# A change to a kernel

A Trainium2 kernel in raw Bass. Each change is traced through the code before it is run; then its result is given, and at the end why.

## The inputs

The reference program's inputs, by name, type and shape:

~~~text
x: float32 [128, 128, 128]
adj: float32 [128, 128]
L0_gnn_edge_bias: float32 [128, 128]
L0_gnn_gate_weight: float32 [128, 1]
L0_gnn_bias_gate: float32 [128, 1]
L0_gnn_out_edge_bias: float32 [128, 128]
L0_gnn_out_gate_weight: float32 [128, 1]
L0_gnn_out_bias_gate: float32 [128, 1]
L0_gnn_loop_gate: float32 [128, 1]
L1_gnn_Wg0: float32 [128, 128]
L1_gnn_bg0: float32 [128]
L1_gnn_Wg1: float32 [128, 128]
L1_gnn_bg1: float32 [128]
L1_gnn_Wih: float32 [4, 512, 128]
L1_gnn_Whh: float32 [4, 512, 128]
L1_gnn_bih: float32 [4, 512]
L1_gnn_bhh: float32 [4, 512]
L2_gnn_W1: float32 [256, 128]
L2_gnn_b1: float32 [256]
L2_gnn_g1: float32 [256]
L2_gnn_be1: float32 [256]
L2_gnn_W2: float32 [128, 256]
L2_gnn_b2: float32 [128]
L2_gnn_g2: float32 [128]
L2_gnn_be2: float32 [128]
L3_gnn_W: float32 [128, 384]
~~~

## The kernel

This version passes the check below. Parts that the changes do not touch are left out, as marked.

~~~python
from contextlib import ExitStack
import concourse.bass as bass
from concourse import mybir
F32 = mybir.dt.float32
F32R = mybir.dt.float32r
ALU = mybir.AluOpType
ACT = mybir.ActivationFunctionType
AX = mybir.AxisListType.X
B, N, D = 128, 128, 128
GB = 4
S = 2
NIT = B // (GB * S)
NG = B // GB
C = GB * N
H1 = 2
NH, HD = 4, 32
EPS = 1e-5
MASKED = -3.0e38
MAXW = 4
GI, GF, GG, GO = range(4)
class Steps:
    def __init__(self, *names):
        self.at = {n: k + 1 for k, n in enumerate(names)}
        self.total = len(names)
    def done(self, it, name):
        return it * self.total + (self.total + self.at[name])
    def done_before(self, it, name):
        return it * self.total + self.at[name]
UNITS = [(1, 0, N, 0, GB // 2), (1, 0, N, GB // 2, GB // 2)]
UNITS += [(p, j, N // p, 0, GB) for p in range(2, MAXW + 1) for j in range(p)]
NU = len(UNITS)
PRE_PE = Steps("gates", "in", "out", "ax0", "xw0", "xw1", "ax1")
PRE_DVE = Steps("gates", "in", "out", "acc_in", "acc_out", "y", "stats", "aggr", "x1", "xw0", "xw1", "h_lo")
PRE_ACT = Steps("gates", "loop", "ax0", "h1", "h2")
PRE_POOL = Steps("veps", "rstd")
CELL_PE = Steps(*[f"{u}{x}" for u in range(NU) for x in ("ig", "fo")])
CELL_ACT = Steps(*[f"{u}{x}" for u in range(NU) for x in (("i", "g", "o", "t") if UNITS[u][1] == 0 else ("i", "g", "f", "o", "t"))])
CELL_DVE = Steps(*[f"{u}{x}" for u in range(NU) for x in (("c", "h") if UNITS[u][1] == 0 else ("ig", "fc", "c", "h"))])
POST_PE = Steps("hT", "agg", "w1a", "w1b")
POST_DVE = Steps("y", "stats", "aggr", "x2", "agg_hi", "bna", "bnb")
POST_ACT = Steps("agg")
POST_POOL = Steps("veps", "rstd", "agg_lo")
KEEP = Steps("keep")
MLP_PE = Steps("w1a", "w1b", "w2")
MLP_ACT = Steps("h0", "h1")
MLP_OUT = Steps("out")
MLP_DVE = Steps("hi0", "lo0", "bn")
CUT = Steps("agg")
FILL = {
# ... lines 50 to 54 left out
    10: [("post", 1, "agg"), ("pre", 0, "stats")], 11: [("post", 0, "cut"), ("pre", 1, "stats")],
    12: [("post", 1, "cut"), ("pre", 0, "x1")], 13: [("pre", 1, "x1")], 14: [("post", 0, "w1a"), ("pre", 0, "ax0")],
    15: [("post", 1, "w1a"), ("pre", 1, "ax0")], 16: [("pre", 0, "xw0")], 17: [("pre", 0, "h1"), ("pre", 1, "xw0")],
    18: [("post", 0, "w1b"), ("pre", 0, "xw1"), ("pre", 1, "h1")], 19: [("post", 1, "w1b"), ("pre", 1, "xw1")],
    20: [("pre", 0, "ax1")], 21: [("pre", 1, "ax1")],
}
SHIFT = {"pre": 1, "keep": 0, "post": -1}
IN_PE, IN_ACT = Steps("zt"), Steps("z")
IN_DVE, IN_POOL = Steps("y", "stats", "aggr", "x3"), Steps("veps", "rstd")
QKV_PE, QKV_ACT = Steps("x3t", "k", "q", "v"), Steps("x3t", "k", "q", "v")
ATT_PE = Steps("sc0", "sc1", "sc2", "pt0", "sc3", "pt1", "pv0", "pt2", "pv1", "pt3", "pv2", "pv3")
ATT_ACT = Steps("exp0", "exp1", "pt0", "exp2", "pt1", "exp3", "pt2", "pt3")
ATT_DVE = Steps("m0", "max0", "m1", "max1", "m2", "max2", "m3", "max3")
ATT_POOL = Steps("sub0", "sub1", "sub2", "sub3")
SAVE_ACT = Steps("x3k")
OUT_DVE, OUT_POOL, OUT_ACT = Steps("rec", "att", "stats", "aggr"), Steps("y", "veps", "rstd", "mr", "shift"), Steps("out")
def exists(it):
    return not isinstance(it, int) or 0 <= it < NIT
def shift(it, s, n):
    return it + (s + n) // S, (s + n) % S
def each(it, s, n, piece, *args):
    jt, js = shift(it, s, n)
    if exists(jt):
        piece(jt, js, *args)
def over(eng, body, ahead=1, first=None):
    for it in range(-ahead if first is None else first, 1):
        body(it)
    with eng.Fori(1, NIT - ahead) as it:
        body(it)
    for it in range(NIT - ahead, NIT + 1):
        body(it)
def build(nc, t, out):
    x2_dram = nc.dram_tensor("x2_dram", (N, B, D), F32, kind="Internal").ap()
    with ExitStack() as top:
        def sb(name, shape, ctx=top, dtype=F32):
            return ctx.enter_context(nc.sbuf_tensor(name, shape, dtype))
        def parts(name, shape, ctx=top):
            return [sb(f"{name}_{k}", shape, ctx, F32R) for k in ("hi", "lo")]
        def whole(part):
            return part.bitcast(F32)
        def split_matmul(pe, dst, weights, moving, start=True, stop=True):
            (w_hi, w_lo), (m_hi, m_lo) = weights, moving
            pe.matmul(dst, w_hi, m_hi, start=start, stop=False)
            pe.matmul(dst, w_lo, m_hi, start=False, stop=False)
            return pe.matmul(dst, w_hi, m_lo, start=False, stop=stop)
        def sem(name, ctx=top):
            return ctx.enter_context(nc.semaphore(name))
        def flat(ap):
            return ap.rearrange("p a b -> p (a b)")
        bank = [top.enter_context(nc.psum_tensor(f"bank{k}", [128, 512], F32)) for k in range(8)]
# ... lines 105 to 110 left out
        w3 = sb("w3", [128, 3 * D])
# ... lines 112 to 118 left out
        def settle(eng):
            eng.sem_inc(carrier, 1)
        with ExitStack() as one:
# ... lines 122 to 162 left out
            with ExitStack() as zero:
                pool_set, dve_set, dve_link, pe_set = (sem(n, zero) for n in ("pool_set", "dve_set", "dve_link", "pe_set"))
                tmp, tmp2, origin, an = (sb(n, [128, 128], zero) for n in ("tmp", "tmp2", "origin", "an"))
                with nc.Block() as block:
# ... lines 167 to 170 left out
                    CONSTS = 16 * (len(loads) + 2)
                    @block.sync
                    def _(sp):
                        for dst, src in adj_loads:
                            sp.dma_start(dst[:], src).then_inc(adj_in, 16)
                        sp.dma_start(gate_w[:], t["gate_w"]).then_inc(consts_in, 16)
                        sp.dma_start(gate_b[:, 0:2], t["gate_b"]).then_inc(consts_in, 16)
                        for dst, src in loads[:3]:
                            sp.dma_start(dst[:], src).then_inc(consts_in, 16)
                        for s in range(S):
                            load_x(sp, 0, s)
                        for dst, src in loads[3:]:
                            sp.dma_start(dst[:], src).then_inc(consts_in, 16)
                    @block.gpsimd
                    def _(pool):
                        pool.memset(ident[:], 0.0).then_inc(pool_set, 1)
                        pool.memset(minus_half[:], -0.5).then_inc(pool_set, 1)
                        pool.wait_ge(pool_set, 2)
                        pool.affine_select(out=ident[:], in_=ident[:], compare_op=ALU.not_equal, fill=1.0, base=0,
                                           pattern=[[-1, 128]], channel_multiplier=1).then_inc(pool_set, 1)
                        pool.memset(gate_b[:, 2:3], 0.0).then_inc(pool_set, 1)
                        pool.wait_ge(dve_set, 11)
                        pool.tensor_tensor(deg[:, 4:5], deg[:, 3:4], minus_half[:, 0:1], ALU.pow).then_inc(pool_set, 1)
                    @block.vector
                    def _(dve):
                        done = [0]
                        def step(ins):
                            done[0] += 1
                            ins.then_inc(dve_set, 1)
                            dve.wait_ge(dve_set, done[0])
                        dve.wait_ge(adj_in, 16 * len(adj_loads))
                        dve.wait_ge(pool_set, 3)
                        step(nc.vector.tensor_scalar(tmp[:], adjT[:], 0.0, None, ALU.is_gt))
                        step(nc.vector.scalar_tensor_tensor(tmp2[:], adjT[:], 0.0, tmp[:], ALU.min, ALU.add))
                        step(nc.vector.tensor_tensor(w_inT[:], tmp2[:], adjT[:], ALU.mult))
                        step(nc.vector.tensor_scalar(tmp[:], adj[:], 0.0, None, ALU.is_gt))
                        step(nc.vector.scalar_tensor_tensor(origin[:], adj[:], 0.0, tmp[:], ALU.min, ALU.add))
                        step(nc.vector.tensor_tensor(w_outT[:], origin[:], adjT[:], ALU.mult))
                        step(nc.vector.tensor_tensor(an[:], adj[:], ident[:], ALU.add))
                        step(nc.vector.reduce_sum(deg[:, 0:1], an[:], AX))
                        step(nc.vector.tensor_tensor(tmp[:], adjT[:], ident[:], ALU.add))
                        step(nc.vector.tensor_tensor(tmp2[:], ident[:], an[:], ALU.mult))
                        nc.vector.reduce_sum(deg[:, 1:2], tmp[:], AX)
                        nc.vector.reduce_sum(deg[:, 2:3], tmp2[:], AX).then_inc(dve_link, 1)
                        dve.wait_ge(dve_link, 1)
                        nc.vector.tensor_tensor(deg[:, 5:6], deg[:, 1:2], deg[:, 2:3], ALU.subtract).then_inc(dve_link, 1)
                        dve.wait_ge(dve_link, 2)
                        step(nc.vector.tensor_tensor(deg[:, 3:4], deg[:, 0:1], deg[:, 5:6], ALU.add))
                        step(nc.vector.tensor_scalar(mask[:], adj[:], 0.0, MASKED, ALU.is_equal, ALU.mult))
                        dve.wait_ge(consts_in, CONSTS)
                        step(nc.vector.tensor_tensor(b_cell[:], bih[:], bhh[:], ALU.add))
                        dve.wait_ge(pool_set, 5)
                        step(nc.vector.tensor_scalar(tmp[:], ident[:], deg[:, 4:5], None, ALU.mult))
                        dve.wait_ge(pe_set, 1)
                        step(nc.vector.tensor_scalar(a_hatT[:], bank[0][:, 0:128], deg[:, 4:5], None, ALU.mult))
                        dve.wait_ge(pe_set, 2)
                        step(nc.vector.tensor_copy(a_bg0[:], bank[1][:, 0:128]))
                    @block.tensor
                    def _(pe):
                        pe.wait_ge(dve_set, 14)
                        pe.matmul(bank[0][:, 0:128], an[:], tmp[:], start=True, stop=True).then_inc(pe_set, 1)
                        pe.wait_ge(consts_in, CONSTS)
                        pe.matmul(bank[1][:, 0:128], bg0[:], adjT[:], start=True, stop=True).then_inc(pe_set, 1)
            split_set = sem("split_set", one)
            x2_out = [sem(f"x2_out{s}", one) for s in range(S)]
# ... lines 236 to 240 left out
            PB = [bank[0], bank[1]]
            QB = [bank[2], bank[3]]
            PT, QT = [tile[0], tile[1]], [tile[2], tile[3]]
            GATE = [[bank[4], bank[5]], [bank[6], bank[7]]]
            weight_loads = [(wihT, t["wihT"]), (whhT, t["whhT"]), (w1T, t["w1T"]), (w2T, t["w2T"]), (w3, t["w3"])]
            def body_of(unit, piece):
                def body(it):
                    def fill(k):
# ... lines 249 to 259 left out
            with nc.Block() as block:
                @block.sync
                def _(sp):
                    for s in range(S):
                        sp.sem_inc(x2_out[s], 16)
                        sp.sem_inc(agg_out[s], 16)
                    def body(it):
                        if exists(it - 1):
                            for s in range(S):
                                sp.wait_ge(post_dve[s], POST_DVE.done(it - 1, "x2"))
                                settle(sp)
                                sp.dma_start(x2_dram[:, group(it - 1, s), :], x2[s][:]).then_inc(x2_out[s], 16)
                                sp.wait_ge(post_act[s], POST_ACT.done(it - 1, "agg"))
                                settle(sp)
                                sp.dma_start(agg_all[:, group(it - 1, s), :], agg[s][:]).then_inc(agg_out[s], 16)
                        if exists(it + 2):
                            for s in range(S):
                                sp.wait_ge(pre_dve[s], PRE_DVE.done_before(it + 2, "y"))
                                settle(sp)
                                sp.wait_ge(pre_pe[s], PRE_PE.done_before(it + 2, "gates"))
                                settle(sp)
                                load_x(sp, it + 2, s)
                    for dst, src in weight_loads:
                        sp.dma_start(dst[:], src).then_inc(weights_in, 16)
                    for it in (-1, 0):
                        body(it)
                    with sp.Fori(1, NIT - 2) as it:
                        body(it)
                    for it in (NIT - 2, NIT - 1, NIT):
                        body(it)
                    for s in range(S):
                        sp.wait_ge(agg_out[s], 16 * NIT + 16)
                        sp.wait_ge(x2_out[s], 16 * NIT + 16)
# ... lines 293 to 445 left out
                def _(dve):
# ... lines 447 to 527 left out
                    def post(it, s, name):
# ... lines 529 to 556 left out
                        elif name in ("w1a", "w1b"):
# ... lines 558 to 560 left out
                            dve.bn_stats(stats.rearrange("p a b -> p (a b)"), QB[s][:]).then_inc(post_dve[s], 1)
                    def piece(stage, it, s, name):
                        if stage != "keep":
                            (pre if stage == "pre" else post)(it, s, name)
                    over(dve, body_of(cell, piece))
                @block.gpsimd
                def _(pool):
                    for s in range(S):
                        pool.sem_inc(pre_pool[s], PRE_POOL.total)
                        pool.sem_inc(keep_pool[s], KEEP.total)
                        pool.sem_inc(post_pool[s], POST_POOL.total)
                    def rstd(r, mv, done, steps, it):
                        settle(pool)
                        pool.tensor_scalar(r[:], mv[:, :, 1], EPS, None, ALU.add).then_inc(done, 1)
                        pool.wait_ge(done, steps.done(it, "veps"))
                        pool.tensor_tensor(r[:], r[:], minus_half[:], ALU.pow).then_inc(done, 1)
                    def piece(stage, it, s, name):
                        if name == "cut":
                            pool.wait_ge(post_dve[s], POST_DVE.done(it, "agg_hi"))
                            pool.tensor_tensor(aggs[s][1][:], agg[s][:], whole(aggs[s][0][:]), ALU.subtract).then_inc(post_pool[s], 1)
                        elif stage == "pre" and name == "stats":
                            pool.wait_ge(pre_dve[s], PRE_DVE.done(it, "aggr"))
                            rstd(ln_r[s], ln_mv[s], pre_pool[s], PRE_POOL, it)
                        elif name == "stats":
                            pool.wait_ge(post_dve[s], POST_DVE.done(it, "aggr"))
                            rstd(post_r[s], post_mv[s], post_pool[s], POST_POOL, it)
                        elif name == "keep":
                            pool.wait_ge(post_dve[s], POST_DVE.done_before(it, "y"))
                            settle(pool)
                            pool.wait_ge(pre_dve[s], PRE_DVE.done(it, "x1"))
                            settle(pool)
                            pool.tensor_copy(x1k[s][:], x1[s][:]).then_inc(keep_pool[s], 1)
                    body = body_of(lambda it, s, u, inside: inside(), piece)
                    body(-1)
                    pool.wait_ge(weights_in, 16 * len(weight_loads))
                    for k, (w, (hi, lo)) in enumerate(((wihT[:, 0, :], wih1s), (w1T[:], w1s))):
                        pool.tensor_copy(hi[:], w).then_inc(split_set, 1)
                        pool.wait_ge(split_set, 2 * k + 1)
                        pool.tensor_tensor(lo[:], w, whole(hi[:]), ALU.subtract).then_inc(split_set, 1)
                    over(pool, body, first=0)
        bn1_mv = sb("bn1_mv", [128, H1, 2])
# ... lines 602 to 605 left out
        def bn_dve(dve, s_dve, s_pool, n, stats, mv, b, g, be, scale, shift):
            count = [0]
            def step(ins):
                ins.then_inc(s_dve, 1)
                count[0] += 1
                dve.wait_ge(s_dve, count[0])
            for k in range(n):
                step(dve.bn_aggr(mv[k], stats[k]))
            mean_ap = bn_mean(mv, n)
            step(dve.tensor_tensor(bn_tmp[:, 0:n], mean_ap, b, ALU.add))
            step(dve.tensor_tensor(bn_tmp[:, n:2 * n], b, bn_tmp[:, 0:n], ALU.subtract))
            dve.wait_ge(s_pool, 2)
            step(dve.tensor_tensor(scale, scale, g, ALU.mult))
            step(dve.tensor_tensor(bn_tmp[:, 0:n], bn_tmp[:, n:2 * n], scale, ALU.mult))
            step(dve.tensor_tensor(shift, bn_tmp[:, 0:n], be, ALU.add))
            return count[0]
        def bn_mean(mv, n):
            return bn1_mv[:, :, 0] if n == H1 else bn2_mv[:, 0:1]
        def bn_pool(pool, s_dve, s_pool, n, var, scale):
            pool.wait_ge(s_dve, n)
            pool.tensor_scalar(scale, var, EPS, None, ALU.add).then_inc(s_pool, 1)
            pool.wait_ge(s_pool, 1)
            pool.tensor_tensor(scale, scale, minus_half[:, 0:n], ALU.pow).then_inc(s_pool, 1)
        with ExitStack() as two:
# ... lines 630 to 648 left out
            with nc.Block() as block:
                @block.gpsimd
                def _(pool):
                    for s in range(S):
                        pool.sem_inc(cut_pool[s], CUT.total)
                    pool.wait_ge(w_hi_done, 1)
                    pool.tensor_tensor(w2s[1][:], w2T[:, 0, :], whole(w2s[0][:]), ALU.subtract).then_inc(w_lo_done, 1)
                    def agg_lo(it, s):
                        pool.wait_ge(cut_dve[s], CUT.done(it, "agg"))
                        settle(pool)
                        pool.tensor_tensor(aggs[s][1][:], cols(it, s), whole(aggs[s][0][:]), ALU.subtract).then_inc(cut_pool[s], 1)
                    def group(it, s):
                        each(it, s, 2, agg_lo)
                    body = groups(group)
                    body(-1)
                    bn_pool(pool, bn1_dve, bn1_pool, H1, bn1_mv[:, :, 1], bn1_scale[:])
                    over(pool, body, first=0)
                @block.tensor
                def _(pe):
                    for s in range(S):
                        pe.sem_inc(mlp_pe[s], MLP_PE.total)
                    pe.wait_ge(w_lo_done, 1)
                    def first(it, s):
                        for h in range(H1):
                            pe.wait_ge(mlp_act[s], MLP_ACT.done_before(it, f"h{h}"))
                            pe.wait_ge(cut_pool[s], CUT.done(it, "agg"))
                            split_matmul(pe, W1B[s][h][:], [w[:, h * 128:(h + 1) * 128] for w in w1s],
                                         [flat(a[:]) for a in aggs[s]]).then_inc(mlp_pe[s], 1)
                    def second(it, s):
                        pe.wait_ge(mlp_out[s], MLP_OUT.done_before(it, "out"))
                        pe.wait_ge(mlp_dve[s], MLP_DVE.done_before(it, "bn"))
                        pe.wait_ge(mlp_dve[s], MLP_DVE.done(it, "lo0"))
                        split_matmul(pe, W2B[s][:], [w[:] for w in w2s], [h[:] for h in hids[s]], stop=False)
                        pe.wait_ge(mlp_act[s], MLP_ACT.done(it, "h1"))
                        pe.matmul(W2B[s][:], w2T[:, 1, :], hid1[s][:, 1, :], start=False, stop=True).then_inc(mlp_pe[s], 1)
                    def group(it, s):
                        each(it, s, -1, second)
                        each(it, s, 1, first)
                    over(pe, groups(group))
                @block.scalar
                def _(act):
                    for s in range(S):
                        act.sem_inc(mlp_act[s], MLP_ACT.total)
                        act.sem_inc(mlp_out[s], MLP_OUT.total)
                    act.activation(w2s[0][:], w2T[:, 0, :], ACT.Copy).then_inc(w_hi_done, 1)
                    act.wait_ge(bn1_dve, BN1_DONE)
                    def hidden(it, s):
                        for h, name in enumerate(("w1a", "w1b")):
                            if h:
                                act.wait_ge(mlp_pe[s], MLP_PE.done_before(it, "w2"))
                            else:
                                act.wait_ge(mlp_dve[s], MLP_DVE.done_before(it, "lo0"))
                            settle(act)
                            act.wait_ge(mlp_pe[s], MLP_PE.done(it, name))
                            act.activation(hid1[s][:, h, :], W1B[s][h][:], ACT.Relu, bias=bn1_shift[:, h:h + 1],
                                           scale=bn1_scale[:, h:h + 1]).then_inc(mlp_act[s], 1)
                    def output(it, s):
                        act.wait_ge(mlp_dve[s], MLP_DVE.done(it, "bn"))
                        settle(act)
                        act.activation(cols(it, s), W2B[s][:].rearrange("p (b n) -> p b n", b=GB),
                                       ACT.Copy).then_inc(mlp_out[s], 1)
                    def group(it, s):
                        each(it, s, 0, hidden)
                        each(it, s, -2, output)
                    over(act, groups(group))
                @block.vector
                def _(dve):
                    for s in range(S):
                        dve.sem_inc(mlp_dve[s], MLP_DVE.total)
                        dve.sem_inc(cut_dve[s], CUT.total)
                    def agg_hi(it, s):
                        dve.wait_ge(mlp_pe[s], MLP_PE.done_before(it, "w1b"))
                        settle(dve)
                        dve.tensor_copy(aggs[s][0][:], cols(it, s)).then_inc(cut_dve[s], 1)
                    def half0(it, s):
                        dve.wait_ge(mlp_act[s], MLP_ACT.done(it, "h0"))
                        dve.wait_ge(mlp_pe[s], MLP_PE.done_before(it, "w2"))
                        dve.tensor_copy(hids[s][0][:], hid1[s][:, 0, :]).then_inc(mlp_dve[s], 1)
                        dve.wait_ge(mlp_dve[s], MLP_DVE.done(it, "hi0"))
                        dve.tensor_tensor(hids[s][1][:], hid1[s][:, 0, :], whole(hids[s][0][:]),
                                          ALU.subtract).then_inc(mlp_dve[s], 1)
                    def stats(it, s):
                        dve.wait_ge(mlp_pe[s], MLP_PE.done(it, "w2"))
                        settle(dve)
                        dve.bn_stats(bn2_stats[:, bass.ds(it * S + s, 1), :].rearrange("p a b -> p (a b)"),
                                     W2B[s][:]).then_inc(mlp_dve[s], 1)
                    def group(it, s):
                        each(it, s, -2, stats)
                        each(it, s, 2, agg_hi)
                        each(it, s, 0, half0)
                    body = groups(group)
                    body(-1)
                    n = bn_dve(dve, bn1_dve, bn1_pool, H1, [bn1_stats[:, h, :, :].rearrange("p a b -> p (a b)") for h in range(H1)],
                               [bn1_mv[:, h, :] for h in range(H1)], bn1_par[:, 0, :], bn1_par[:, 1, :], bn1_par[:, 2, :],
                               bn1_scale[:], bn1_shift[:])
                    assert n == BN1_DONE
                    over(dve, body, first=0)
        with ExitStack() as three:
            def sb3(name, shape):
                return sb(name, shape, three)
            bn2_dve, bn2_pool = sem("bn2_dve", three), sem("bn2_pool", three)
            fixed_set = sem("fixed_set", three)
            x2_in, out_done = ([sem(f"{n}{s}", three) for s in range(S)] for n in ("x2_in", "out_done"))
            in_pe, in_act, in_dve, in_pool, qkv_pe, qkv_act, att_pe, att_act, att_dve, att_pool, save_act, out_dve, out_pool, out_act = (
                [sem(f"{n}{s}", three) for s in range(S)]
                for n in ("in_pe", "in_act", "in_dve", "in_pool", "qkv_pe", "qkv_act", "att_pe", "att_act", "att_dve",
                          "att_pool", "save_act", "out_dve", "out_pool", "out_act"))
            x2b = [sb3(f"x2b{s}", [128, GB, D]) for s in range(S)]
            z, ya, yc, x3, x3k, x3T, qT, fin = ([sb3(f"{n}{s}", [128, GB, D]) for s in range(S)]
                                                    for n in ("z", "ya", "yc", "x3_", "x3k", "x3T", "qT", "fin"))
            kH = [sb3(f"kH{s}", [128, GB, NH, N]) for s in range(S)]
            v = [sb3(f"v{s}", [128, GB, NH, HD + 1]) for s in range(S)]
            pr = [[sb3(f"pr{s}{b}", [128, NH, N]) for b in range(GB)] for s in range(S)]
            prT = [sb3(f"prT{k}", [128, NH, N]) for k in range(2)]
            mx = [sb3(f"mx{s}", [128, GB, NH]) for s in range(S)]
            rec = [sb3(f"rec{s}", [128, GB, NH]) for s in range(S)]
            in_s, out_s = ([sb3(f"{n}{s}", [128, GB, 6]) for s in range(S)] for n in ("in_s", "out_s"))
            in_mv, out_mv = ([sb3(f"{n}{s}", [128, GB, 2]) for s in range(S)] for n in ("in_mv", "out_mv"))
            in_r, out_r, out_mr, out_sh = ([sb3(f"{n}{s}", [128, GB]) for s in range(S)]
                                           for n in ("in_r", "out_r", "out_mr", "out_sh"))
            PTB = [tile[0], tile[1]]
            OB = [bank[6 + k][:, 0:2 * NH * (HD + 1)].rearrange("p (b h e) -> p b h e", b=2, h=NH) for k in range(2)]
            SB, ST = bank[2:6], tile[2:6]
            X3T_T, K_B, Q_B, V_B, Z_T = 3, 0, 1, 1, 2
            BN2_DONE = 1 + 5
            SCALE = float(1.0 / HD ** 0.5)
            def group3(it, s):
                return bass.ds(it * (S * GB) + s * GB, GB)
            def halves(slot):
                def body(it):
                    for s in range(S):
                        for b in range(GB):
                            slot(it, s, b)
                return body
            def graph(it, s, b, lag, piece):
                n = (b - lag) // GB
                each(it, s, n, piece, (b - lag) % GB)
            with nc.Block() as block:
                @block.sync
                def _(sp):
                    for s in range(S):
                        sp.sem_inc(out_done[s], 16)
                    def load(it, s):
                        sp.wait_ge(in_dve[s], IN_DVE.done_before(it, "y"))
                        settle(sp)
                        sp.dma_start(x2b[s][:], x2_dram[:, group3(it, s), :]).then_inc(x2_in[s], 16)
                    def store(it, s):
                        sp.wait_ge(out_act[s], OUT_ACT.done(it, "out"))
                        settle(sp)
                        sp.dma_start(out[:, group3(it, s), :], fin[s][:]).then_inc(out_done[s], 16)
                    def body(it):
                        for s in range(S):
                            each(it, s, 4, load)
                            each(it, s, -2, store)
                    over(sp, body, 2)
                    for s in range(S):
                        sp.wait_ge(out_done[s], 16 * NIT + 16)
                @block.gpsimd
                def _(pool):
                    for sems, steps in ((in_pool, IN_POOL), (att_pool, ATT_POOL), (out_pool, OUT_POOL)):
                        for s in range(S):
                            pool.sem_inc(sems[s], steps.total)
                    for s in range(S):
                        pool.memset(v[s][:, :, :, HD:HD + 1], 1.0).then_inc(fixed_set, 1)
                        pool.memset(kH[s][:], 0.0).then_inc(fixed_set, 1)
                    bn_pool(pool, bn2_dve, bn2_pool, 1, bn2_mv[:, 1:2], bn2_scale[:])
                    def rstd(r, mv, done, steps, it):
                        settle(pool)
                        pool.tensor_scalar(r[:], mv[:, :, 1], EPS, None, ALU.add).then_inc(done, 1)
                        pool.wait_ge(done, steps.done(it, "veps"))
                        pool.tensor_tensor(r[:], r[:], minus_half[:], ALU.pow).then_inc(done, 1)
                    def sub(it, s, b):
                        pool.wait_ge(att_dve[s], ATT_DVE.done(it, f"max{b}"))
                        pool.tensor_tensor(pr[s][b][:], pr[s][b][:], mx[s][:, b, :].unsqueeze(2).broadcast_to([128, NH, N]),
                                           ALU.subtract).then_inc(att_pool[s], 1)
                    def in_norm(it, s):
                        pool.wait_ge(in_dve[s], IN_DVE.done(it, "aggr"))
                        rstd(in_r[s], in_mv[s], in_pool[s], IN_POOL, it)
                    def residual(it, s):
                        pool.wait_ge(save_act[s], SAVE_ACT.done(it, "x3k"))
                        pool.wait_ge(out_dve[s], OUT_DVE.done(it, "att"))
                        pool.tensor_tensor(yc[s][:], yc[s][:], x3k[s][:], ALU.add).then_inc(out_pool[s], 1)
                    def last_norm(it, s):
                        pool.wait_ge(out_act[s], OUT_ACT.done_before(it, "out"))
                        pool.wait_ge(out_dve[s], OUT_DVE.done(it, "aggr"))
                        rstd(out_r[s], out_mv[s], out_pool[s], OUT_POOL, it)
                        pool.wait_ge(out_pool[s], OUT_POOL.done(it, "rstd"))
                        pool.tensor_tensor(out_mr[s][:], out_r[s][:], out_mv[s][:, :, 0], ALU.mult).then_inc(out_pool[s], 1)
                        pool.wait_ge(out_pool[s], OUT_POOL.done(it, "mr"))
                        settle(pool)
                        pool.tensor_scalar(out_sh[s][:], out_mr[s][:], -1.0, None, ALU.mult).then_inc(out_pool[s], 1)
                    def slot(it, s, b):
                        if b == 3:
                            each(it, s, -1, residual)
                        each(it, s, 0, sub, b)
                        if b == 0:
                            each(it, s, 2, in_norm)
                        if b == 1:
                            each(it, s, -2, last_norm)
                    over(pool, halves(slot), 2)
                @block.tensor
                def _(pe):
                    for sems, steps in ((in_pe, IN_PE), (qkv_pe, QKV_PE), (att_pe, ATT_PE)):
                        for s in range(S):
                            pe.sem_inc(sems[s], steps.total)
                    def turn_tile(dst, src):
                        for b in range(GB):
                            last = pe.transpose(dst[:, b, :], src[:, b, :], ident[:])
                        return last
                    def other(it, s, sems, steps, name):
                        if s:
                            pe.wait_ge(sems[0], steps.done(it, name))
                        else:
                            pe.wait_ge(sems[1], steps.done_before(it, name))
                    def zt(it, s):
                        other(it, s, in_dve, IN_DVE, "y")
                        if not isinstance(it, int) or S * it + s >= 3:
                            jt, js = shift(it, s, -3)
                            pe.wait_ge(att_dve[js], ATT_DVE.done(jt, "m2"))
                        pe.wait_ge(in_act[s], IN_ACT.done(it, "z"))
                        turn_tile(ST[Z_T], z[s]).then_inc(in_pe[s], 1)
                    def x3t(it, s):
                        pe.wait_ge(att_dve[s], ATT_DVE.done_before(it, "m3"))
                        other(it, s, qkv_act, QKV_ACT, "x3t")
                        pe.wait_ge(in_dve[s], IN_DVE.done(it, "x3"))
                        turn_tile(ST[X3T_T], x3[s]).then_inc(qkv_pe[s], 1)
                    def k(it, s):
                        other(it, s, att_dve, ATT_DVE, "m0")
                        pe.wait_ge(qkv_act[s], QKV_ACT.done(it, "x3t"))
                        pe.matmul(SB[K_B][:], w3[:, D:2 * D], flat(x3T[s][:]), start=True, stop=True).then_inc(qkv_pe[s], 1)
                    def q(it, s):
                        other(it, s, att_dve, ATT_DVE, "m1")
                        pe.matmul(SB[Q_B][:], w3[:, 0:D], flat(x3T[s][:]), start=True, stop=True).then_inc(qkv_pe[s], 1)
                    def vee(it, s):
                        pe.wait_ge(qkv_act[s], QKV_ACT.done(it, "q"))
                        for b in range(GB):
                            last = pe.matmul(ST[V_B][:, b, :], x3T[s][:, b, :], w3[:, 2 * D:3 * D], start=True, stop=True)
                        last.then_inc(qkv_pe[s], 1)
                    def scores(it, s, b):
                        if b == 0:
                            pe.wait_ge(qkv_act[s], QKV_ACT.done(it, "q"))
                        if b == 1:
                            pe.wait_ge(qkv_act[s], QKV_ACT.done(it, "v"))
                        if b == 2 and exists(it + 1):
                            pe.wait_ge(in_dve[s], IN_DVE.done(it + 1, "y"))
                        if b == 3:
                            jt, js = shift(it, s, 1)
                            if exists(jt):
                                pe.wait_ge(qkv_act[js], QKV_ACT.done(jt, "x3t"))
                            else:
                                other(it, s, att_dve, ATT_DVE, "m3")
                        pe.matmul(SB[b][:], qT[s][:, b, :], flat(kH[s][:, b]), start=True, stop=True).then_inc(att_pe[s], 1)
                    def turn(it, s, b):
                        if b < 2:
                            other(it, s, att_act, ATT_ACT, f"pt{b + 2}")
                        pe.wait_ge(att_act[s], ATT_ACT.done(it, f"exp{b}"))
                        turn_tile(PTB[b % 2], pr[s][b]).then_inc(att_pe[s], 1)
                    def values(it, s, b):
                        if b == 0:
                            other(it, s, out_dve, OUT_DVE, "att")
                            pe.wait_ge(qkv_act[s], QKV_ACT.done(it, "v"))
                        pe.wait_ge(att_act[s], ATT_ACT.done(it, f"pt{b}"))
                        for h in range(NH):
                            last = pe.matmul(OB[b // 2][:, b % 2, h, :], prT[b % 2][:, h, :], v[s][:, b, h, :],
                                             start=True, stop=True)
                        last.then_inc(att_pe[s], 1)
                    def slot(it, s, b):
                        if b == 0:
                            each(it, s, 0, scores, 0)
                        if b == 3:
                            each(it, s, 3, zt)
                        each(it, s, 1, (x3t, k, q, vee)[b])
                        graph(it, s, b, 2, turn)
                        if b < 3:
                            each(it, s, 0, scores, b + 1)
                        graph(it, s, b, 3, values)
                    pe.wait_ge(fixed_set, 2 * S)
                    over(pe, halves(slot), 2)
                @block.scalar
                def _(act):
                    for sems, steps in ((in_act, IN_ACT), (qkv_act, QKV_ACT), (att_act, ATT_ACT), (save_act, SAVE_ACT),
                                        (out_act, OUT_ACT)):
                        for s in range(S):
                            act.sem_inc(sems[s], steps.total)
                    act.wait_ge(bn2_dve, BN2_DONE)
                    act.wait_ge(fixed_set, 2 * S)
                    def norm(dst, src, r, sh):
                        for b in range(GB):
                            last = act.activation(dst[:, b, :], src[:, b, :], ACT.Identity, bias=sh[:, b:b + 1],
                                                  scale=r[:, b:b + 1])
                        return last
                    def batch_norm(it, s):
                        act.wait_ge(in_pe[s], IN_PE.done_before(it, "zt"))
                        settle(act)
                        act.activation(z[s][:], agg_all[:, group3(it, s), :], ACT.Identity, bias=bn2_shift[:, 0:1],
                                       scale=bn2_scale[:, 0:1]).then_inc(in_act[s], 1)
                    def keep(it, s):
                        act.wait_ge(out_pool[s], OUT_POOL.done_before(it, "y"))
                        act.wait_ge(in_dve[s], IN_DVE.done(it, "x3"))
                        act.activation(x3k[s][:], x3[s][:], ACT.Copy).then_inc(save_act[s], 1)
                    def copy(it, s, name, dst, src):
                        act.wait_ge(qkv_pe[s], QKV_PE.done(it, name))
                        act.activation(dst, src, ACT.Copy).then_inc(qkv_act[s], 1)
                    def x3t(it, s):
                        copy(it, s, "x3t", x3T[s][:], ST[X3T_T])
                    def k(it, s):
                        act.wait_ge(qkv_pe[s], QKV_PE.done(it, "k"))
                        for h in range(NH):
                            rows = slice(h * HD, (h + 1) * HD)
                            last = act.activation(kH[s][rows, :, h, :], ST[K_B][rows], ACT.Copy)
                        last.then_inc(qkv_act[s], 1)
                    def q(it, s):
                        copy(it, s, "q", qT[s][:], ST[Q_B])
                    def vee(it, s):
                        copy(it, s, "v", v[s][:, :, :, 0:HD], ST[V_B].rearrange("p b (h e) -> p b h e", h=NH))
                    def exp(it, s, b):
                        act.wait_ge(att_pool[s], ATT_POOL.done(it, f"sub{b}"))
                        act.activation(pr[s][b][:], pr[s][b][:], ACT.Exp).then_inc(att_act[s], 1)
                    def turned(it, s, b):
                        act.wait_ge(att_pe[s], ATT_PE.done(it, f"pt{b}"))
                        act.activation(prT[b % 2][:], PTB[b % 2], ACT.Copy).then_inc(att_act[s], 1)
                    def last_norm(it, s):
                        act.wait_ge(out_pool[s], OUT_POOL.done(it, "shift"))
                        act.wait_ge(out_done[s], it * 16 + 16)
                        settle(act)
                        norm(fin[s], yc[s], out_r[s], out_sh[s]).then_inc(out_act[s], 1)
                    def slot(it, s, b):
                        graph(it, s, b, 1, exp)
                        each(it, s, 1, (x3t, k, q, vee)[b])
                        graph(it, s, b, 2, turned)
                        if b == 0:
                            each(it, s, 3, batch_norm)
                            each(it, s, 0, keep)
                        if b == 3:
                            each(it, s, -2, last_norm)
                    over(act, halves(slot), 2)
                @block.vector
                def _(dve):
                    for sems, steps in ((in_dve, IN_DVE), (att_dve, ATT_DVE), (out_dve, OUT_DVE)):
                        for s in range(S):
                            dve.sem_inc(sems[s], steps.total)
                    n = bn_dve(dve, bn2_dve, bn2_pool, 1, [bn2_stats[:].rearrange("p a b -> p (a b)")], [bn2_mv[:]],
                               bn2_par[:, 0:1], bn2_par[:, 1:2], bn2_par[:, 2:3], bn2_scale[:], bn2_shift[:])
                    assert n == BN2_DONE
                    def norm_stats(it, y, st, mv, done, steps):
                        settle(dve)
                        for b in range(GB):
                            last = dve.bn_stats(st[:, b, :], y[:, b, :])
                        last.then_inc(done, 1)
                        dve.wait_ge(done, steps.done(it, "stats"))
                        settle(dve)
                        for b in range(GB):
                            last = dve.bn_aggr(mv[:, b, :], st[:, b, :])
                        last.then_inc(done, 1)
                    def residual(it, s):
                        dve.wait_ge(x2_in[s], it * 16 + 16)
                        dve.wait_ge(in_pe[s], IN_PE.done(it, "zt"))
                        dve.tensor_tensor(ya[s][:], ST[Z_T], x2b[s][:], ALU.add).then_inc(in_dve[s], 1)
                    def in_stats(it, s):
                        dve.wait_ge(in_dve[s], IN_DVE.done(it, "y"))
                        norm_stats(it, ya[s], in_s[s], in_mv[s], in_dve[s], IN_DVE)
                    def in_norm(it, s):
                        dve.wait_ge(save_act[s], SAVE_ACT.done_before(it, "x3k"))
                        dve.wait_ge(qkv_pe[s], QKV_PE.done_before(it, "x3t"))
                        dve.wait_ge(in_pool[s], IN_POOL.done(it, "rstd"))
                        settle(dve)
                        for b in range(GB):
                            last = dve.tensor_scalar(x3[s][:, b, :], ya[s][:, b, :], in_mv[s][:, b, 0:1],
                                                     in_r[s][:, b:b + 1], ALU.subtract, ALU.mult)
                        last.then_inc(in_dve[s], 1)
                    def mask_max(it, s, b):
                        dve.wait_ge(att_pe[s], ATT_PE.done(it, f"sc{b}"))
                        dve.scalar_tensor_tensor(pr[s][b][:], ST[b], SCALE, mask[:].unsqueeze(1).broadcast_to([128, NH, N]),
                                                 ALU.mult, ALU.add).then_inc(att_dve[s], 1)
                        dve.wait_ge(att_dve[s], ATT_DVE.done(it, f"m{b}"))
                        dve.reduce_max(mx[s][:, b, :], pr[s][b][:], AX).then_inc(att_dve[s], 1)
                    def over_sums(it, s):
                        dve.wait_ge(att_pe[s], ATT_PE.done(it, "pv3"))
                        settle(dve)
                        for k in range(2):
                            last = dve.reciprocal(rec[s][:, 2 * k:2 * k + 2, :], OB[k][:, :, :, HD])
                        last.then_inc(out_dve[s], 1)
                        dve.wait_ge(out_dve[s], OUT_DVE.done(it, "rec"))
                        dve.wait_ge(out_act[s], OUT_ACT.done_before(it, "out"))
                        for k in range(2):
                            last = dve.tensor_tensor(
                                yc[s][:, 2 * k:2 * k + 2, :].rearrange("p b (h e) -> p b h e", h=NH), OB[k][:, :, :, 0:HD],
                                rec[s][:, 2 * k:2 * k + 2, :].unsqueeze(3).broadcast_to([128, 2, NH, HD]), ALU.mult)
                        last.then_inc(out_dve[s], 1)
                    def out_stats(it, s):
                        dve.wait_ge(out_pool[s], OUT_POOL.done(it, "y"))
                        norm_stats(it, yc[s], out_s[s], out_mv[s], out_dve[s], OUT_DVE)
                    def slot(it, s, b):
                        each(it, s, 0, mask_max, b)
                        if b == 3:
                            each(it, s, 3, residual)
                        if b == 0:
                            each(it, s, 2, in_stats)
                        if b == 1:
                            each(it, s, -2, out_stats)
                        if b == 2:
                            each(it, s, -1, over_sums)
                            each(it, s, 2, in_norm)
                    over(dve, halves(slot), 2)
def kernel(**inputs):
    import numpy as np
    import concourse.bacc as _bacc
    from concourse.bass_utils import run_bass_kernel_spmd as _run
    a = {k: np.asarray(v) for k, v in inputs.items()}
    l0, l1, l2 = "L0_gnn_", "L1_gnn_", "L2_gnn_"
    def gates_last(b):
        return b.reshape(MAXW, 4, 128).transpose(2, 0, 1).reshape(128, MAXW * 4)
# ... lines 1061 to 1076 left out
    t = {k: nc.dram_tensor(f"in_{k}", arrays[f"in_{k}"].shape, F32, kind="ExternalInput").ap() for k in lay}
    out = nc.dram_tensor("out_dram", (N, B, D), F32, kind="ExternalOutput").ap()
# ... lines 1079 to 1082 left out
~~~

## The check

Each version is built for the chip and then run in the instruction-level simulator with its race detector on. The run must end, and the outputs must be finite and agree with the reference within bounds. A version can fail by a data race, a semaphore race, a deadlock, NaN or inf, wrong values, a read of memory that it has not written, or a refusal by the build. The simulator fills memory that was never written with NaN and refuses most reads of bytes that still belong to an earlier tile.

## Change 1, to the kernel above

~~~diff
--- before.py
+++ after.py
@@ -61,7 +61,7 @@
 SHIFT = {"pre": 1, "keep": 0, "post": -1}
 IN_PE, IN_ACT = Steps("zt"), Steps("z")
 IN_DVE, IN_POOL = Steps("y", "stats", "aggr", "x3"), Steps("veps", "rstd")
-QKV_PE, QKV_ACT = Steps("x3t", "k", "q", "v"), Steps("x3t", "k", "q", "v")
+QKV_PE, QKV_ACT, QKV_DVE, QKV_POOL = Steps("x3t", "v", "k", "q"), Steps("x3t", "v", "k", "q"), Steps("hi"), Steps("lo")
 ATT_PE = Steps("sc0", "sc1", "sc2", "pt0", "sc3", "pt1", "pv0", "pt2", "pv1", "pt3", "pv2", "pv3")
 ATT_ACT = Steps("exp0", "exp1", "pt0", "exp2", "pt1", "exp3", "pt2", "pt3")
 ATT_DVE = Steps("m0", "max0", "m1", "max1", "m2", "max2", "m3", "max3")
@@ -747,15 +747,18 @@
             def sb3(name, shape):
                 return sb(name, shape, three)
             bn2_dve, bn2_pool = sem("bn2_dve", three), sem("bn2_pool", three)
-            fixed_set = sem("fixed_set", three)
+            fixed_set, w_split = sem("fixed_set", three), sem("w_split", three)
             x2_in, out_done = ([sem(f"{n}{s}", three) for s in range(S)] for n in ("x2_in", "out_done"))
-            in_pe, in_act, in_dve, in_pool, qkv_pe, qkv_act, att_pe, att_act, att_dve, att_pool, save_act, out_dve, out_pool, out_act = (
+            in_pe, in_act, in_dve, in_pool, qkv_pe, qkv_act, qkv_dve, qkv_pool, att_pe, att_act, att_dve, att_pool, save_act, out_dve, out_pool, out_act = (
                 [sem(f"{n}{s}", three) for s in range(S)]
-                for n in ("in_pe", "in_act", "in_dve", "in_pool", "qkv_pe", "qkv_act", "att_pe", "att_act", "att_dve",
+                for n in ("in_pe", "in_act", "in_dve", "in_pool", "qkv_pe", "qkv_act", "qkv_dve", "qkv_pool", "att_pe", "att_act", "att_dve",
                           "att_pool", "save_act", "out_dve", "out_pool", "out_act"))
             x2b = [sb3(f"x2b{s}", [128, GB, D]) for s in range(S)]
             z, ya, yc, x3, x3k, x3T, qT, fin = ([sb3(f"{n}{s}", [128, GB, D]) for s in range(S)]
                                                     for n in ("z", "ya", "yc", "x3_", "x3k", "x3T", "qT", "fin"))
+            x3s = [parts(f"x3s{s}", [128, GB, N], three) for s in range(S)]
+            wks, wqs = parts("wks", [128, D], three), parts("wqs", [128, D], three)
+            wk, wq = w3[:, D:2 * D], w3[:, 0:D]
             kH = [sb3(f"kH{s}", [128, GB, NH, N]) for s in range(S)]
             v = [sb3(f"v{s}", [128, GB, NH, HD + 1]) for s in range(S)]
             pr = [[sb3(f"pr{s}{b}", [128, NH, N]) for b in range(GB)] for s in range(S)]
@@ -769,7 +772,7 @@
             PTB = [tile[0], tile[1]]
             OB = [bank[6 + k][:, 0:2 * NH * (HD + 1)].rearrange("p (b h e) -> p b h e", b=2, h=NH) for k in range(2)]
             SB, ST = bank[2:6], tile[2:6]
-            X3T_T, K_B, Q_B, V_B, Z_T = 3, 0, 1, 1, 2
+            X3T_T, V_B, K_B, Q_B, Z_T = 3, 0, 1, 0, 2
             BN2_DONE = 1 + 5
             SCALE = float(1.0 / HD ** 0.5)
             def group3(it, s):
@@ -805,12 +808,16 @@
                         sp.wait_ge(out_done[s], 16 * NIT + 16)
                 @block.gpsimd
                 def _(pool):
-                    for sems, steps in ((in_pool, IN_POOL), (att_pool, ATT_POOL), (out_pool, OUT_POOL)):
+                    for sems, steps in ((in_pool, IN_POOL), (qkv_pool, QKV_POOL), (att_pool, ATT_POOL), (out_pool, OUT_POOL)):
                         for s in range(S):
                             pool.sem_inc(sems[s], steps.total)
                     for s in range(S):
                         pool.memset(v[s][:, :, :, HD:HD + 1], 1.0).then_inc(fixed_set, 1)
                         pool.memset(kH[s][:], 0.0).then_inc(fixed_set, 1)
+                    for k, (w, (hi, lo)) in enumerate(((wk, wks), (wq, wqs))):
+                        pool.tensor_copy(hi[:], w).then_inc(w_split, 1)
+                        pool.wait_ge(w_split, 2 * k + 1)
+                        pool.tensor_tensor(lo[:], w, whole(hi[:]), ALU.subtract).then_inc(w_split, 1)
                     bn_pool(pool, bn2_dve, bn2_pool, 1, bn2_mv[:, 1:2], bn2_scale[:])
                     def rstd(r, mv, done, steps, it):
                         settle(pool)
@@ -824,6 +831,9 @@
                     def in_norm(it, s):
                         pool.wait_ge(in_dve[s], IN_DVE.done(it, "aggr"))
                         rstd(in_r[s], in_mv[s], in_pool[s], IN_POOL, it)
+                    def x3_lo(it, s):
+                        pool.wait_ge(qkv_dve[s], QKV_DVE.done(it, "hi"))
+                        pool.tensor_tensor(x3s[s][1][:], x3T[s][:], whole(x3s[s][0][:]), ALU.subtract).then_inc(qkv_pool[s], 1)
                     def residual(it, s):
                         pool.wait_ge(save_act[s], SAVE_ACT.done(it, "x3k"))
                         pool.wait_ge(out_dve[s], OUT_DVE.done(it, "att"))
@@ -843,6 +853,7 @@
                         each(it, s, 0, sub, b)
                         if b == 0:
                             each(it, s, 2, in_norm)
+                            each(it, s, 1, x3_lo)
                         if b == 1:
                             each(it, s, -2, last_norm)
                     over(pool, halves(slot), 2)
@@ -872,23 +883,22 @@
                         other(it, s, qkv_act, QKV_ACT, "x3t")
                         pe.wait_ge(in_dve[s], IN_DVE.done(it, "x3"))
                         turn_tile(ST[X3T_T], x3[s]).then_inc(qkv_pe[s], 1)
-                    def k(it, s):
+                    def vee(it, s):
                         other(it, s, att_dve, ATT_DVE, "m0")
                         pe.wait_ge(qkv_act[s], QKV_ACT.done(it, "x3t"))
-                        pe.matmul(SB[K_B][:], w3[:, D:2 * D], flat(x3T[s][:]), start=True, stop=True).then_inc(qkv_pe[s], 1)
-                    def q(it, s):
-                        other(it, s, att_dve, ATT_DVE, "m1")
-                        pe.matmul(SB[Q_B][:], w3[:, 0:D], flat(x3T[s][:]), start=True, stop=True).then_inc(qkv_pe[s], 1)
-                    def vee(it, s):
-                        pe.wait_ge(qkv_act[s], QKV_ACT.done(it, "q"))
                         for b in range(GB):
                             last = pe.matmul(ST[V_B][:, b, :], x3T[s][:, b, :], w3[:, 2 * D:3 * D], start=True, stop=True)
                         last.then_inc(qkv_pe[s], 1)
+                    def k(it, s):
+                        other(it, s, att_dve, ATT_DVE, "m1")
+                        pe.wait_ge(qkv_pool[s], QKV_POOL.done(it, "lo"))
+                        split_matmul(pe, SB[K_B][:], [w[:] for w in wks], [flat(x[:]) for x in x3s[s]]).then_inc(qkv_pe[s], 1)
+                    def q(it, s):
+                        pe.wait_ge(qkv_act[s], QKV_ACT.done(it, "v"))
+                        split_matmul(pe, SB[Q_B][:], [w[:] for w in wqs], [flat(x[:]) for x in x3s[s]]).then_inc(qkv_pe[s], 1)
                     def scores(it, s, b):
                         if b == 0:
                             pe.wait_ge(qkv_act[s], QKV_ACT.done(it, "q"))
-                        if b == 1:
-                            pe.wait_ge(qkv_act[s], QKV_ACT.done(it, "v"))
                         if b == 2 and exists(it + 1):
                             pe.wait_ge(in_dve[s], IN_DVE.done(it + 1, "y"))
                         if b == 3:
@@ -917,12 +927,13 @@
                             each(it, s, 0, scores, 0)
                         if b == 3:
                             each(it, s, 3, zt)
-                        each(it, s, 1, (x3t, k, q, vee)[b])
+                        each(it, s, 1, (x3t, vee, k, q)[b])
                         graph(it, s, b, 2, turn)
                         if b < 3:
                             each(it, s, 0, scores, b + 1)
                         graph(it, s, b, 3, values)
                     pe.wait_ge(fixed_set, 2 * S)
+                    pe.wait_ge(w_split, 4)
                     over(pe, halves(slot), 2)
                 @block.scalar
                 def _(act):
@@ -974,7 +985,7 @@
                         norm(fin[s], yc[s], out_r[s], out_sh[s]).then_inc(out_act[s], 1)
                     def slot(it, s, b):
                         graph(it, s, b, 1, exp)
-                        each(it, s, 1, (x3t, k, q, vee)[b])
+                        each(it, s, 1, (x3t, vee, k, q)[b])
                         graph(it, s, b, 2, turned)
                         if b == 0:
                             each(it, s, 3, batch_norm)
@@ -984,7 +995,7 @@
                     over(act, halves(slot), 2)
                 @block.vector
                 def _(dve):
-                    for sems, steps in ((in_dve, IN_DVE), (att_dve, ATT_DVE), (out_dve, OUT_DVE)):
+                    for sems, steps in ((in_dve, IN_DVE), (qkv_dve, QKV_DVE), (att_dve, ATT_DVE), (out_dve, OUT_DVE)):
                         for s in range(S):
                             dve.sem_inc(sems[s], steps.total)
                     n = bn_dve(dve, bn2_dve, bn2_pool, 1, [bn2_stats[:].rearrange("p a b -> p (a b)")], [bn2_mv[:]],
@@ -1004,6 +1015,10 @@
                         dve.wait_ge(x2_in[s], it * 16 + 16)
                         dve.wait_ge(in_pe[s], IN_PE.done(it, "zt"))
                         dve.tensor_tensor(ya[s][:], ST[Z_T], x2b[s][:], ALU.add).then_inc(in_dve[s], 1)
+                    def x3_hi(it, s):
+                        dve.wait_ge(qkv_pe[s], QKV_PE.done_before(it, "q"))
+                        dve.wait_ge(qkv_act[s], QKV_ACT.done(it, "x3t"))
+                        dve.tensor_copy(x3s[s][0][:], x3T[s][:]).then_inc(qkv_dve[s], 1)
                     def in_stats(it, s):
                         dve.wait_ge(in_dve[s], IN_DVE.done(it, "y"))
                         norm_stats(it, ya[s], in_s[s], in_mv[s], in_dve[s], IN_DVE)
@@ -1044,6 +1059,7 @@
                             each(it, s, 3, residual)
                         if b == 0:
                             each(it, s, 2, in_stats)
+                            each(it, s, 1, x3_hi)
                         if b == 1:
                             each(it, s, -2, out_stats)
                         if b == 2:
~~~

### Trace

1. Hunks in order.
 - Steps: `QKV_PE` and `QKV_ACT` become x3t, v, k, q. New `QKV_DVE` (hi) and `QKV_POOL` (lo), one step each.
 - Allocation: semaphores `w_split`, `qkv_dve`, `qkv_pool`; F32R pairs `x3s[s]` [128,4,128], `wks`, `wqs` [128,128].
 - Constants: `V_B` 1→0, `K_B` 0→1, `Q_B` 1→0, so V uses bank 2, K bank 3, Q bank 2.
 - Pool: splits of wk and wq; `x3_lo` in slot b 0.
 - PE: `vee`, `k`, `q` rewritten; the scores wait on "v" at b 1 removed; slot order `(x3t, vee, k, q)[b]`; a wait on `w_split` 4.
 - ACT: slot order `(x3t, vee, k, q)[b]`.
 - DVE: initial increment of `qkv_dve`; `x3_hi` in slot b 0.

2. Counters. With four steps, `done(0,"v")` is 4+2=6, and both PE and ACT emit x3t, v, k, q in slots 0, 1, 2, 3, so increment 6 is the v one. `qkv_dve` and `qkv_pool` start at 1; `done(0,"hi")` = 0+1+1 = 2, met by the first `x3_hi`. Each semaphore has a single incrementing engine. `x3_hi` for it=0 waits `done_before(0,"q")` = 4, met by PE's initial increment. The counts agree.

3. Weight split. Pool runs `tensor_copy` to 1, waits 1, subtracts to 2, copies to 3, waits `2*1+1` = 3, subtracts to 4. PE's `pe.wait_ge(w_split, 4)` stands before `over`. The w3 DMA counts into `weights_in`, which Pool waited for in phase one (`pool.wait_ge(weights_in, 16 * len(weight_loads))`), and Pool itself does the reading here. All operands are in SBUF. Written before read.

4. Operand shapes. `split_matmul` gets weights [128,128] and moving [128,512] F32R, with a 512-column fp32 output in one bank. The Trainium skill's PSUM page limits one matmul output to a 2 KiB bank; 512×4 = 2048 bytes fits. start is true only on the first of the three, so the bits are cleared once and nothing else opens a group in that bank in between. New growth is 8192 bytes for `x3s` plus 2048 for the weights per partition; the total cannot be formed from the printed lines.

5. Can banks 2 and 3 collide? Number the groups g = 2*it+s. In group g's slots PE issues scores0(g) on bank 2, x3t(g+1) on bank 5, scores1(g) on bank 3, then vee(g+1) on bank 2, scores2(g), k(g+1) on bank 3, scores3(g), and q(g+1) on bank 2.
 - vee waits m0 of group g through `other`, so DVE has read bank 2.
 - k waits m1 of group g, so bank 3 is free.
 - q waits `QKV_ACT.done(it, "v")`, so ACT has read V from bank 2.
 - scores0(g+1) waits ACT q, which ACT issues after k; scores1(g+1) on bank 3 therefore also follows the ACT read of K. The removed "v" wait is covered for the bank.

 The banks hold.

6. Does a new reader of x3T meet its overwriting? ACT x3t of the group two later writes `x3T[s]`. It waits for PE x3t of that group, which PE issues after k of the earlier group, and k waited `QKV_POOL.done(it, "lo")`. Lo waited for hi. Both new readers are ahead of the overwrite.

7. Overwriting of `x3s`: `x3_hi` waits q of the previous use of the stream, and q completes after k; lo follows hi. For the first PE read, k waits lo. Closed by `dve.wait_ge(qkv_pe[s], QKV_PE.done_before(it, "q"))`.

8. Deadlock check in slot 0 of g: PE x3t(g+1) needs x3 from slot 2 of g-1. ACT x3t(g+1) follows exp3(g-1). DVE hi(g+1) follows `in_stats`, and Pool lo(g+1) follows `in_norm`, which needs that `in_stats`. PE needs lo only in slot 2. No cycle appears.

9. The moved writes by ACT: kH, qT and v. kH[s] and qT[s] of group g+1 were last used by group g-1, whose scores3 was issued in PE's slot 2 of g-1. K and Q copies follow matmuls issued later than that, so these are ordered.

10. Is `v[s]` of group g+1 free when vee's copy runs? Groups g+1 and g-1 have the same s, hence the same buffer. `graph(it, s, b, 3, values)` gives: slot (g,3) values0 of g; slot (g,0) values1 of g-1; slot (g,1) values2 of g-1; slot (g,2) values3 of g-1. Formerly vee(g+1) stood in slot (g,3), after values3 of g-1 in PE order, so its completion covered every earlier read. Now it stands in slot (g,1), before `graph(..., 3, values)` of that same slot.

11. Run g=1 (it=0, s=1). PE slot b=1: `vee` for it=1, s=0 writes bank 2 and increments `qkv_pe[0]`; then turn(g=0, b=3); scores2(g=1); then values(g=0, b=2), which reads `v[0][:, 2, h, :]`. ACT slot b=1: exp0 of g=1, then `copy(it, s, "v", v[s][:, :, :, 0:HD], ST[V_B]...)` into `v[0]`, all four b. Its only wait is `QKV_PE.done(1, "v")`, met before values2 is issued.

12. Does any wait order values2 ahead of or behind that copy? values2 waits `ATT_ACT.done(0, "pt2")`, which ACT issued in slot (1,0), before the copy. The preceding turn waits exp3 of g=0, also slot (1,0). scores2 waits `in_dve` y of the next iteration, from a zt that PE issued earlier, and no `qkv_act` v. ACT waits for nothing after values2. So PE's read and ACT's write of the same bytes of `v[0]` are unordered in both directions.

13. values3 of g=0 waits pt3, and ACT issues `turned` for that pt3 after the vee copy in the same slot. Its read is thus ordered, but after the overwrite: it uses group 2's values with group 0's probabilities. That is a wrong result on every schedule too, found only when outputs are compared.

14. Ranking. The unordered access at group 1 is met during the run by the race detector; the wrong values of step 13 accompany it and would show later. Finite data stay finite, since `v[0]` holds written values either way. The forecast is a data race on `v[s]`, between ACT's early copy of V and PE's values matmul for the group two back.

Verdict before the run: it fails with a data race (chance of passing: 3 in 100).

### Result

The version failed with a data race.

~~~text
RaceCondition: Single-core race (core 0)
WRITE(v0) without proper synchronization with prior op READ(v0) which is PE instruction #3862, but this WRITE is only synchronized with PE instructions through #3856.
Prior Instruction I-4211 :  PE Matmult wait:S[att_act0]>=15 out=[dt.float32@bank7_set:[[512, 128], [1, 33]]] in=[dt.float32@v0_set+264:[[528, 128], [1, 33]], dt.float32@prT0_set:[[512, 128], [1, 128]]] start_tensor_calc=True stop_tensor_calc=True tile_size=(128, 128) tile_position=(0, 0) 
Current Instruction I-4876 : ACT Activation wait:S[qkv_pe0]>=10 out=[dt.float32@v0_set:[[528, 128], [33, 16], [1, 32]]] in=[dt.float32@bank2_set:[[512, 128], [1, 512]], 0, 1, 0] func=ActivationFunctionType.Copy  update:S[qkv_act0]++1
~~~

## Trying a fix

Steps 10 to 12 found it: READ PE #3862 is values2, since `v0_set+264` is b 2 at 132 per b; the WRITE, I-4876, is the early V copy, covered only through #3856. The repair must order that copy after `pv3` and issue it after `pt3`.

~~~diff
--- before.py
+++ after.py
@@ -62,5 +62,5 @@
 IN_PE, IN_ACT = Steps("zt"), Steps("z")
 IN_DVE, IN_POOL = Steps("y", "stats", "aggr", "x3"), Steps("veps", "rstd")
-QKV_PE, QKV_ACT, QKV_DVE, QKV_POOL = Steps("x3t", "v", "k", "q"), Steps("x3t", "v", "k", "q"), Steps("hi"), Steps("lo")
+QKV_PE, QKV_ACT, QKV_DVE, QKV_POOL = Steps("x3t", "v", "k", "q"), Steps("x3t", "k", "v", "q"), Steps("hi"), Steps("lo")
 ATT_PE = Steps("sc0", "sc1", "sc2", "pt0", "sc3", "pt1", "pv0", "pt2", "pv1", "pt3", "pv2", "pv3")
 ATT_ACT = Steps("exp0", "exp1", "pt0", "exp2", "pt1", "exp3", "pt2", "pt3")
@@ -972,4 +972,5 @@
                         copy(it, s, "q", qT[s][:], ST[Q_B])
                     def vee(it, s):
+                        act.wait_ge(att_pe[s], ATT_PE.done_before(it, "pv3"))
                         copy(it, s, "v", v[s][:, :, :, 0:HD], ST[V_B].rearrange("p b (h e) -> p b h e", h=NH))
                     def exp(it, s, b):
@@ -986,5 +987,5 @@
                     def slot(it, s, b):
                         graph(it, s, b, 1, exp)
-                        each(it, s, 1, (x3t, vee, k, q)[b])
+                        each(it, s, 1, (x3t, k, vee, q)[b])
                         graph(it, s, b, 2, turned)
                         if b == 0:
~~~

The V copy now waits for `pv3` of the stream's previous group. ACT issues `pt3` one slot earlier, so values3 can finish. K's copy moves to slot 1 and waits for PE's slot 2, whose inputs m1 and lo need nothing later from ACT. PE's q still waits for V to leave bank 2, and `QKV_ACT` matches the new emission order. The main risks are a missed cycle between queues and a fault hidden behind this one. Chance of passing: 87 in 100.

The patched version passed the check.

The run confirms that the V copy behind `pv3`, with K's copy ahead of it, ends the race without a deadlock or wrong values; the patched version was not run on a chip. The patch cures the fault and keeps the split and PE's early vee. It gives up ACT's V copy in slot 1, and ACT now reaches `pt3` only after PE's k of slot 2. The wait and the reordering were not tested apart.

## Why change 1 failed

A copy into a reused buffer must follow the last read of its previous contents, and a wait for the copy's own producer gives that only if the producer is itself ordered after those reads. Before the change vee stood after values3 on PE. The Trainium skill's TensorE page says matmuls complete in program order, so the "v" wait covered all the reads.

On a chip the result would be wrong too (not run): ACT is strict FIFO and issues `turned` for pt3 after the V copy, so values3 uses the V of the group two later.

The trace in hindsight. The forecast was right. Steps 10 to 12 decided it and hold. Step 13's wrong values are a second effect of the same move, not reached by this run. The patched version does not have them, since its V copy waits for `pv3`. Step 4 left the space total open; the run got past allocation, which settles it. The bank order of step 5 and the deadlock check of step 8 drew no complaint before the race. The patched version, with PE's order unchanged and ACT's K and V copies exchanged, ran to the end and passed.

To carry over. When a producer is moved to an earlier slot of a software pipeline, list the previous user's reads of its destination buffer that lag into later slots, and check whether the copy's waits still follow the last of them. A freed PSUM bank says nothing about the SBUF buffer.
